# A change to a kernel

A Trainium2 kernel in raw Bass. Each change is traced through the code before it is run; then its result is given, and at the end why.

## The inputs

From the reference program:

~~~python
kernel_name = 'mk_seq_postln_d2_jaxref_r8_128fe3'
~~~

The reference program's inputs, by name, type and shape:

~~~text
L0_attn_x: float32 [16, 256, 128]
L0_attn_Wqkv: float32 [128, 384]
L0_attn_Wproj: float32 [128, 128]
L0_attn_bproj: float32 [128]
L0_attn_q_scale: float32 [8]
L0_attn_k_scale: float32 [8]
L0_ffn_gate_w: float32 [16, 128]
L0_ffn_w1: float32 [16, 128, 512]
L0_ffn_w2: float32 [16, 512, 128]
L1_attn_Wq: float32 [128, 128]
L1_attn_Wk: float32 [128, 128]
L1_attn_Wv: float32 [128, 1024]
L1_attn_Wo: float32 [1024, 128]
L1_ffn_cn_w1: float32 [128, 128]
L1_ffn_cn_b1: float32 [128]
L1_ffn_cn_w2: float32 [128, 64]
L1_ffn_cn_b2: float32 [64]
L1_ffn_cn_w3: float32 [64, 32]
L1_ffn_cn_b3: float32 [32]
L1_ffn_cn_w4: float32 [32, 1]
L1_ffn_cn_b4: float32 [1]
L1_ffn_gc_w1: float32 [128, 64]
L1_ffn_gc_b1: float32 [64]
L1_ffn_gc_w2: float32 [64, 32]
L1_ffn_gc_b2: float32 [32]
L1_ffn_gc_w3: float32 [32, 1]
L1_ffn_gc_b3: float32 [1]
L1_ffn_adaptive_range: float32 [1]
~~~

## The kernel

This version passes the check below. Parts that the changes do not touch are left out, as marked.

~~~python
from contextlib import ExitStack
import concourse.bass as bass
from concourse import mybir
FP32 = mybir.dt.float32
BF16 = mybir.dt.bfloat16
I32 = mybir.dt.int32
U32 = mybir.dt.uint32
ALU = mybir.AluOpType
ACT = mybir.ActivationFunctionType
AX = mybir.AxisListType
P = 128
B, N, C = 16, 256, 128
NB = N // P
T = B * N
H, HD = 16, 8
DV = 64
PAIRS = H // 2
QUADS = H // 4
# ... lines 19 to 28 left out
        self.eng, self.sem, self.per_batch = eng, sem, per_batch
# ... lines 30 to 39 left out
def at_least(eng, sem, value):
    if not isinstance(value, int) or value > 0:
        eng.wait_ge(sem, value)
# ... lines 43 to 45 left out
    for sem, value in waits:
# ... lines 47 to 57 left out
def real(b):
    return not isinstance(b, int) or 0 <= b < B
# ... lines 60 to 75 left out
def constants(nc, k, gate_w, q_scale, k_scale):
    with ExitStack() as ctx:
        sb = lambda name, shape, dt: ctx.enter_context(nc.sbuf_tensor(name, shape, dt))
        sem = lambda name: ctx.enter_context(nc.semaphore(name))
# ... lines 80 to 90 left out
        def _(sp):
            sp.dma_start(gate_rows[:, :], gate_w).then_inc(loaded, 16)
            sp.dma_start(k["qks"][:, :], q_scale[None, :].broadcast_to([P, HD])).then_inc(loaded, 16)
            sp.dma_start(ks[:, :], k_scale[None, :].broadcast_to([P, HD])).then_inc(loaded, 16)
        @block.gpsimd
        def _(pool):
            pool.memset(k["ident"][:, :], 0.0).then_inc(filled, 1)
# ... lines 98 to 103 left out
            pool.affine_select(out=k["ident"][:, :], in_=k["ident"][:, :], compare_op=ALU.not_equal, fill=1.0,
# ... lines 105 to 113 left out
        def _(pe):
            pe.wait_ge(loaded, 48)
            pe.wait_ge(cut, 1)
            pe.transpose(gps[:, :], gate_rows[:, :], k["ident"][0:E, 0:E]).then_inc(gate_turned, 1)
        @block.vector
        def _(dve):
# ... lines 120 to 127 left out
            s.did(dve.tensor_copy(k["ident_bf"][:, :], k["ident"][:, :]))
# ... lines 129 to 143 left out
def l0_layer(nc, k, x, Wqkv, Wproj, bproj, w1, w2, x1_d, disp_d):
    SC = 4 * N
    CHUNKS = QUADS * NB
# ... lines 147 to 152 left out
    with ExitStack() as ctx:
        sb = lambda name, shape, dt: ctx.enter_context(nc.sbuf_tensor("l0_" + name, shape, dt))
        pb = lambda name, shape, dt: ctx.enter_context(nc.psum_tensor("l0_" + name, shape, dt))
        sem = lambda name: ctx.enter_context(nc.semaphore("l0_" + name))
        two = range(2)
# ... lines 158 to 174 left out
        vpad = [sb(f"vpad{i}", [P, NB, QUADS * VQ], FP32) for i in two]
        probs = [sb(f"probs{i}", [P, SC], FP32) for i in range(RING)]
        o_sb = sb("o_sb", [P, 2 * N], FP32)
        rden = sb("rden", [P, NB * H], FP32)
# ... lines 179 to 221 left out
        NORM, SPLIT, ATT, LN, POW, GATE, RANK = 17 + 2 * NB, 2, 2, 1 + 2 * NB + NB, 2, 6, 14
        CONTEXT_AT, GATES_AT = 1, 4
        STATS = 1 + 2 * NB
        V_OUT = NB
# ... lines 226 to 270 left out
        def _(pe):
            ident, ident_bf = k["ident"], k["ident_bf"]
# ... lines 273 to 300 left out
            def step(b, hb, p):
                o = 1 - p
                for c in range(CHUNKS):
                    if c < CHUNKS - 1 and real(b):
                        scores(b, p, c + 1)
                    if c == 6 and real(b + 2):
                        pe.wait_ge(norm_step, (b + 3) * NORM)
                        for n in range(2 * NB):
                            s, j = divmod(n, NB)
                            last = pe.transpose(ps_a[0][:, n * P:(n + 1) * P], qkn[p][:, j, s * C:(s + 1) * C], ident[:, :])
                        last.then_inc(qkT_ps, 1)
                    if c == 0 and real(b + 2):
# ... lines 313 to 315 left out
                        for j in range(NB):
                            last = pe.transpose(ps_a[0][:, j * P:(j + 1) * P], xin[p][:, j, :], ident[:, :])
# ... lines 318 to 327 left out
                    if c == CONTEXT_AT and real(b - 1):
                        pe.wait_ge(o_out, b)
                        at_least(pe, rank_step, (b - 3) * RANK + 2)
                        for q in range(NB):
                            for t in range(2):
                                last = pe.transpose(ps_b[:, (2 * q + t) * P:(2 * q + t + 1) * P],
                                                    o_sb[:, t * N + q * P:t * N + (q + 1) * P], ident[:, :])
# ... lines 335 to 337 left out
                    if c == CONTEXT_AT + 1 and real(b - 1):
                        pe.wait_ge(att_step, b * ATT)
                        for j in range(NB):
                            last = pe.transpose(ps_b[:, j * P:(j + 1) * P], att[:, j * C:(j + 1) * C], ident[:, :])
# ... lines 342 to 350 left out
                    if c == GATES_AT and real(b - 2):
# ... lines 352 to 354 left out
                        for j in range(NB):
                            last = pe.transpose(ps_b[:, j * P:(j + 1) * P], x1[p][:, j, :], ident[:, :])
# ... lines 357 to 383 left out
        def _(act):
            act.dma_start(b_proj[:, :], bproj[None, :].broadcast_to([P, C])).then_inc(w_in, 16)
# ... lines 386 to 395 left out
            def step(b, hb, p):
                o = 1 - p
                for c in range(CHUNKS):
# ... lines 399 to 434 left out
                    if c == CHUNKS - 1 and real(b + 1):
# ... lines 436 to 439 left out
                        for j in range(NB):
                            dst = vpad[o][:, j, :].rearrange("p (q g w) -> p q g w", q=QUADS, w=VW)
                            act.activation(dst[:, :, 0:8:2, 0:HD],
                                           ps_a[1][:, j * C:(j + 1) * C].rearrange("p (q g w) -> p q g w", q=QUADS, w=HD),
# ... lines 444 to 446 left out
        def _(dve):
# ... lines 448 to 450 left out
            dve.tensor_copy(w_val[:, :].rearrange("p (q r w) -> p q r w", q=QUADS, r=2),
                            w_qkv[:, 2 * C:3 * C].rearrange("p (r q w) -> p q r w", q=QUADS, r=2)).then_inc(w_val_set, 1)
# ... lines 453 to 458 left out
            over = lambda a, n: a.unsqueeze(2).broadcast_to([P, a.shape[1], n])
            each = lambda a: a.unsqueeze(1).broadcast_to([P, NB, a.shape[1]])
# ... lines 461 to 513 left out
            def routes(b, hb, p):
                s = route
                slot, limit = picked[:, :, 0], picked[:, :, 1]
                s.did(dve.tensor_tensor(choices[:, :, :, :], slots[:, :, :, :],
                                        hot[:, :, :].unsqueeze(2).broadcast_to([P, NB, 2, E]), ALU.mult))
# ... lines 519 to 540 left out
            def step(b, hb, p):
                o = 1 - p
                if real(b - 1):
# ... lines 544 to 546 left out
                    s.did(dve.reciprocal(rden[:, :], ctxs[:, :, HD]))
                    s.wait()
                    at_least(dve, attT_ps, b - 1)
                    s.did(dve.tensor_tensor(att[:, :].rearrange("p (n w) -> p n w", w=HD), ctxs[:, :, 0:HD],
                                            over(rden[:, :], HD), ALU.mult))
# ... lines 552 to 565 left out
                if real(b + 2):
# ... lines 567 to 570 left out
                    for j in range(NB):
                        scale = nr_t[:, 2 * H * j:2 * H * (j + 1)].rearrange("p (s h) -> p s h", h=H // 2)
                        s.did(dve.tensor_tensor(qkn[p][:, j, :].rearrange("p (s w h) -> p s h w", s=4, h=H // 2),
                                                ps_a[j][:, 0:2 * C].rearrange("p (s h w) -> p s h w", s=4, w=HD),
                                                scale.unsqueeze(3).broadcast_to([P, 4, H // 2, HD]), ALU.mult))
                    s.wait()
                    for j in range(NB):
                        kn = qkn[p][:, j, C:2 * C].rearrange("p (r w h) -> p r w h", r=2, h=H // 2)
                        s.did(dve.tensor_tensor(kn, kn, k["qks"][:, :].unsqueeze(1).unsqueeze(3).broadcast_to([P, 2, HD, H // 2]),
# ... lines 580 to 615 left out
        def _(pool):
# ... lines 617 to 621 left out
            for i in two:
                ones = vpad[i][:, :, :].rearrange("p j (q g w) -> p (j q) g w", q=QUADS, w=VW)[:, :, 0:8:2, HD]
                pool.memset(ones, 1.0).then_inc(v_ones, 1)
            def step(b, hb, p):
                o = 1 - p
                if real(b):
# ... lines 628 to 630 left out
                    pool.tensor_tensor(xr[p][:, :, :], xr[p][:, :, :],
                                       b_proj[:, :].unsqueeze(1).broadcast_to([P, NB, C]), ALU.add).then_inc(xr_step, 1)
# ... lines 633 to 650 left out
def second_layer_weights(sb):
    C2, C4 = C // 2, C // 4
    return {
        "w_qk_in": sb("w_qk_in", [P, 2 * C], FP32), "w_v": sb("w_v", [P, H * DV], FP32),
        "w_o": sb("w_o", [P, PAIRS, C], FP32),
        "sums": sb("sums", [P, QUADS, 32], FP32),
# ... lines 657 to 664 left out
def load_second_layer(pool, k, a, cleared, loaded):
    load = lambda dst, src: pool.dma_start(dst, src).then_inc(loaded, 16)
    column, repeated = (lambda v: v.unsqueeze(1)), (lambda v: v[None, :].broadcast_to([P, 1]))
# ... lines 668 to 673 left out
    for j in range(QUADS):
        pool.memset(k["sums"][:, j, j:32:QUADS], 1.0).then_inc(cleared, 1)
# ... lines 676 to 678 left out
    for u, half in enumerate(a["L1_attn_Wo"].rearrange("(u i d) c -> u d i c", u=2, d=DV)):
        load(k["w_o"][u * DV:(u + 1) * DV, :, :], half)
# ... lines 681 to 698 left out
    pool.wait_ge(cleared, 3 + QUADS)
def experts(nc, k, a, disp_d, eout_d):
    TILES = [(t, min(P, CAP - t)) for t in range(0, CAP, P)]
    FULL = CAP // P
    with ExitStack() as ctx:
        sb = lambda name, shape, dt: ctx.enter_context(nc.sbuf_tensor("ex_" + name, shape, dt))
        pb = lambda name, shape, dt: ctx.enter_context(nc.psum_tensor("ex_" + name, shape, dt))
        sem = lambda name: ctx.enter_context(nc.semaphore("ex_" + name))
        two = range(2)
# ... lines 708 to 721 left out
        real = lambda e: not isinstance(e, int) or 0 <= e < E
# ... lines 723 to 751 left out
        def _(pe):
            def step(e, he, q):
# ... lines 754 to 766 left out
                if real(e + 2):
                    pe.wait_ge(xe_in[p], (half(2) + 1) * LOADS)
                    at_least(pe, xeT_sb, e + 2)
                    for t, n in TILES:
                        last = pe.transpose(ps_x[:, t:t + n], xe[p][0:n, t // P, :], k["ident"][0:n, 0:n])
# ... lines 772 to 814 left out
def second_layer(nc, k, rden_d, x1_d, eout_d, out):
    PRE = 8
    CYCLES, HALVES, GROUPS, GB = 3, 2, 4, 4
    RUNS = CYCLES * HALVES
    W = GB * P
    HB = GROUPS * GB
# ... lines 821 to 824 left out
    with ExitStack() as ctx:
        sb = lambda name, shape, dt: ctx.enter_context(nc.sbuf_tensor("l1_" + name, shape, dt))
        pb = lambda name, shape, dt: ctx.enter_context(nc.psum_tensor("l1_" + name, shape, dt))
        sem = lambda name: ctx.enter_context(nc.semaphore("l1_" + name))
        two = range(2)
# ... lines 830 to 843 left out
        rest = sb("rest", [P, 2 * N], FP32)
        q_ring, k_ring = k["q_ring"], k["k_ring"]
        all_values = sb("values", [P, 2, NB, H * DV], FP32)
        values = [all_values[:, i, :, :] for i in two]
        neg_max = sb("neg_max", [P, 3, 2, 2, 4], BF16)
        max_rows = [sb(f"max_rows{i}", [8, N], BF16) for i in two]
        all_probs = sb("probs", [P, P_RING, 2, 2 * N], FP32)
        probs = [all_probs[:, i, :, :] for i in range(P_RING)]
        ctxs = [sb(f"ctx{i}", [P, PAIRS, N], FP32) for i in two]
        rden = sb("rden", [P, N], FP32)
        rrep = sb("rrep", [P, 2, QUADS, N], FP32)
        y3 = sb("y3", [P, NB, C], FP32)
        by_key = pb("by_key", [P, 2, 512], FP32)
        by_query = pb("by_query", [P, 2, 512], FP32)
        ps_c = pb("ps_c", [P, 2, N], FP32)
        ps_v = pb("ps_v", [P, 512], FP32)
        ps_d = pb("ps_d", [P, 512], FP32)
        ps_m = pb("ps_m", [P, 512], FP32)
        w_turned = sem("w_turned")
        index_set, fetched, xa_in = sem("index_set"), [sem(f"fetched{i}") for i in two], [sem(f"xa_in{i}") for i in two]
        x2_step, pow2, pow3, x3_step = (sem(n) for n in ("x2_step", "pow2", "pow3", "x3_step"))
        xT_ps, xT_sb, qk_ps, hi_sb, split_step, lo_sb = (sem(n) for n in ("xT_ps", "xT_sb", "qk_ps", "hi_sb", "split_step", "lo_sb"))
        stacks_in = [sem(f"stacks_in{i}") for i in range(RINGS)]
        v_ps, v_sb = sem("v_ps"), sem("v_sb")
        query_ps, max_done, combined, rows_ps, rows_sb = (sem(n) for n in ("query_ps", "max_done", "combined", "rows_ps", "rows_sb"))
        rows_in = [sem(f"rows_in{i}") for i in two]
        key_ps, p_sb, masked, ctx_ps, ctx_sb, sum_ps = (sem(n) for n in ("key_ps", "p_sb", "masked", "ctx_ps", "ctx_sb", "sum_ps"))
        rden_sb, rden_out, rrep_in, divided, wo_ps = (sem(n) for n in ("rden_sb", "rden_out", "rrep_in", "divided", "wo_ps"))
        x3 = k["x3"]
        cur = k["w_both"][:, :, :, :].rearrange("p i k (b c) -> p (i k b) c", c=C)
        twisted = all_probs[:, :, :, :].rearrange("p i u (b c) -> p (i u b) c", c=C)
        result = all_values[:, :, :, :].rearrange("p i j (b c) -> p (i j b) c", c=C)
# ... lines 876 to 881 stand in the diff
        h2 = [sb(f"h2_{i}", [P, W], FP32) for i in two]
        h3 = sb("h3", [P, W], FP32)
        tanh_t = sb("tanh_t", [P, HB], FP32)
        coupling = sb("coupling", [P, CYCLES, ALL], FP32)
        product = sb("product", [P, HB], FP32)
        context_sum = sb("context_sum", [P, HALVES, BATCHES], FP32)
        gh1, gh2 = sb("gh1", [F2, BATCHES], FP32), sb("gh2", [F3, BATCHES], FP32)
        tanh_g = sb("tanh_g", [P, BATCHES], FP32)
        base = sb("base", [P, HALVES, BATCHES], FP32)
        crossed = sb("crossed", [P, 2, ALL], FP32)
        straight = sb("straight", [P, 2, ALL], FP32)
        both, squares = sb("both", [P, 2, HB], FP32), sb("squares", [P, 2, HB], FP32)
        moments = sb("moments", [P, 2, ALL], FP32)
        mean_t, mean_sq = sb("mean_t", [P, ALL], FP32), sb("mean_sq", [P, ALL], FP32)
        var, rstd = sb("var", [P, HB], FP32), sb("rstd", [P, HB], FP32)
        factors, shift = sb("factors", [P, 2, ALL], FP32), sb("shift", [P, ALL], FP32)
        ps_t = [by_query[:, i, :] for i in two]
        ps_1 = [ps_m[:, :], by_key[:, 0, :]]
        ps_2 = [by_key[:, 1, :], ps_c[:, :, :].rearrange("p e n -> p (e n)")]
        ps_3, ps_z = ps_d[:, :], ps_d[:, 0:HB]
        ps_g = [ps_d[:, 0:BATCHES], ps_v[:, 0:BATCHES]]
        t_ps, x3T_sb, h1_ps, h1_sb = (sem(n) for n in ("t_ps", "x3T_sb", "h1_ps", "h1_sb"))
        h2_ps, h2_sb, h3_ps, h3_sb, z_ps, tanh_sb = (sem(n) for n in ("h2_ps", "h2_sb", "h3_ps", "h3_sb", "z_ps", "tanh_sb"))
        setup, summed, g_ps, g_sb, base_set = (sem(n) for n in ("setup", "summed", "g_ps", "g_sb", "base_set"))
        twisted_set, moment_step, couple_step = (sem(n) for n in ("twisted_set", "moment_step", "couple_step"))
# ... lines 907 to 912 stand in the diff
        ACT_BLOCKS = 3
        block = ctx.enter_context(nc.Block())
        turned = ps_m[0:8, :].bitcast(BF16)[:, 0:N]
        X2, X3, SPLIT, POW, V_OUT = 4 * NB, 1 + 3 * NB, 2, 2, 2 * NB
        ring_full = lambda b: (b // RINGS + 1) * 16 * SLOT_LOADS
        def rows(dram, b):
            return dram[b * N:(b + 1) * N, :].rearrange("(j p) c -> p j c", p=P)
        def steps(step):
            for b in range(-4, B + 2):
                step(b)
        @block.sync
        def _(sp):
            def rows_to_stack(b, half):
                sp.wait_ge(rows_sb, b * 2 + half + 1)
                for u in two:
                    row = 64 * u + 63
# ... lines 929 to 935 stand in the diff
                    at_least(sp, divided, (b - 1) * QUADS)
                    src = rden_d[b % 2].rearrange("(u e r) n -> u e r n", u=2, e=2)
                    for u in two:
                        sp.dma_start(rrep[u * DV:(u + 1) * DV, :, :, :],
                                     src[u, :, 0:QUADS, :].unsqueeze(0).broadcast_to([DV, 2, QUADS, N])).then_inc(rrep_in, 16)
                if real(b + 4):
                    at_least(sp, x2_step, (b + 2) * X2 + NB)
                    sp.dma_start(xa[b % 2][:, :, :], rows(x1_d, b + 4)).then_inc(xa_in[b % 2], 16)
                if real(b + 2):
                    i = (b + 2) % RINGS
                    at_least(sp, key_ps, (b + 3 - RINGS) * PRE)
                    sp.wait_ge(hi_sb, b + 3)
                    load_slots(sp, 0, parts[b % 2], q_ring[i], k_ring[i], stacks_in[i])
                    sp.wait_ge(split_step, (b + 3) * SPLIT)
                    load_slots(sp, 1, parts[b % 2], q_ring[i], k_ring[i], stacks_in[i])
                    sp.wait_ge(lo_sb, b + 3)
                    load_slots(sp, 2, parts[b % 2], q_ring[i], k_ring[i], stacks_in[i])
                if real(b + 1):
                    rows_to_stack(b + 1, 0)
                    rows_to_stack(b + 1, 1)
            steps(step)
            for g in range(HALVES * GROUPS):
                sp.wait_ge(normed[g], 1)
                sp.dma_start(out[g * W:(g + 1) * W, :].rearrange("(j p) c -> p j c", p=P),
                             result[:, g * GB:(g + 1) * GB, :]).then_inc(stored, 16)
            sp.wait_ge(stored, 16 * HALVES * GROUPS)
        @block.tensor
        def _(pe):
            ident, ident_bf = k["ident"], k["ident_bf"]
            pe.wait_ge(w_turned, 1)
            def x_by_channel(b):
                if real(b):
                    pe.wait_ge(x2_step, (b + 1) * X2)
                    at_least(pe, rows_sb, b * 2 - 2)
                    for j in range(NB):
                        last = pe.transpose(ps_m[:, j * P:(j + 1) * P], x2[b % X2_RING][:, j, :], ident[:, :])
# ... lines 972 to 979 left out
            def values_of(b, n):
                if real(b):
                    j, half = divmod(n, 2)
                    if n == 0:
                        at_least(pe, x3_step, (b - 3) * X3 + 1)
# ... lines 985 to 988 left out
            def scores_by_query(b, c):
                if real(b):
# ... lines 991 to 994 left out
                    for u in two:
                        r = slice(64 * u, 64 * u + 64)
                        pe.matmul(by_query[0:64, u, P:3 * P], ident_bf[r, r], k["corner"][r, :],
                                  start=True, stop=False, skip_group_check=True)
                    for u in two:
                        r = slice(64 - 64 * u, 128 - 64 * u)
                        later = by_query[64:128, u, P:3 * P].rearrange("p (a k) -> p a k", k=P)[:, :, 64:P]
                        pe.matmul(later, ident_bf[r, r], k["corner"][r, :].rearrange("p (a k) -> p a k", k=P)[:, :, 0:64],
                                  start=True, stop=False, skip_group_check=True)
                    for u in two:
                        r = slice(64 * u, 64 * u + 63)
                        pe.matmul(by_query[:, u, 0:2 * P], q_ring[i][r, c, P:N], k_ring[i][r, c, :],
                                  start=False, stop=False, skip_group_check=True)
                    for u in two:
                        r = slice(64 * u, 64 * u + 63)
                        last = pe.matmul(by_query[:, u, 2 * P:3 * P], q_ring[i][r, c, 0:P], k_ring[i][r, c, 0:P],
# ... lines 1011 to 1038 left out
                                         start=True, stop=True)
                    last.then_inc(key_ps, 1)
            def context(b, c):
                if real(b):
                    if c == 0:
                        pe.wait_ge(v_sb, (b + 1) * V_OUT)
                    if c % 2 == 0:
                        at_least(pe, ctx_sb, b * QUADS + c // 2)
                    pe.wait_ge(masked, b * PRE + c + 1)
                    pr = probs[c % P_RING]
                    for kb, first, q0 in ((0, 0, 0), (1, N, P)):
                        for u in two:
                            h = PRE * u + c
                            last = pe.matmul(ps_c[u * DV:(u + 1) * DV, c % 2, q0:N],
                                             values[b % 2][:, kb, h * DV:(h + 1) * DV],
                                             pr[:, u, first:first + N - q0], start=kb == 0, stop=kb == 1)
                    if c % 2:
                        last.then_inc(ctx_ps, 1)
            def denominators(b, j):
                if real(b):
                    if j == 0:
                        at_least(pe, rden_sb, b)
                    for kb, first, q0 in ((0, 0, 0), (1, N, P)):
                        for g in range(4):
                            u, e = divmod(g, 2)
                            last = pe.matmul(ps_d[32 * g:32 * g + 32, q0:N], sums[:, j, :],
                                             probs[(2 * j + e) % P_RING][:, u, first:first + N - q0],
                                             start=j == 0 and kb == 0, stop=j == QUADS - 1 and kb == 1)
                    last.then_inc(sum_ps, 1)
            def project(b, j):
                if real(b):
                    if j == 0:
                        pe.wait_ge(v_sb, min(b + 3, B) * V_OUT)
                        if b < B - 1:
                            pe.wait_ge(divided, (b + 1) * QUADS)
                    for i in range(PAIRS):
                        if j == 0 and b == B - 1 and i % 2 == 0:
                            pe.wait_ge(divided, b * QUADS + i // 2 + 1)
                        last = pe.matmul(ps_v[:, j * C:(j + 1) * C], ctxs[b % 2][:, i, j * P:(j + 1) * P], w_o[:, i, :],
                                         start=i == 0, stop=i == PAIRS - 1)
                    if j == NB - 1:
                        last.then_inc(wo_ps, 1)
            def step(b):
                x_by_channel(b + 2)
                scores_by_key(b, 2)
                context(b, 0)
                scores_by_query(b + 1, 1)
                scores_by_key(b, 3)
                context(b, 1)
                denominators(b, 0)
                queries_keys(b + 2)
                scores_by_query(b + 1, 2)
                scores_by_key(b, 4)
                context(b, 2)
                values_of(b + 1, 0)
                scores_by_query(b + 1, 3)
                scores_by_key(b, 5)
                context(b, 3)
                denominators(b, 1)
                values_of(b + 1, 1)
                scores_by_query(b + 1, 4)
                scores_by_key(b, 6)
                context(b, 4)
                maxima_by_head(b + 1, 0)
                values_of(b + 1, 2)
                scores_by_query(b + 1, 5)
                scores_by_key(b, 7)
                context(b, 5)
                denominators(b, 2)
                values_of(b + 1, 3)
                scores_by_query(b + 1, 6)
                scores_by_key(b + 1, 0)
                context(b, 6)
                project(b - 1, 0)
                scores_by_query(b + 1, 7)
                scores_by_key(b + 1, 1)
                context(b, 7)
                denominators(b, 3)
# ... lines 1117 to 1127 stand in the diff
                at_least(pe, x3T_sb, n * GROUPS + g - 1)
                for j in range(GB):
                    last = pe.transpose(ps_t[g % 2][:, j * P:(j + 1) * P], src[:, s * HB + g * GB + j, :], ident[:, :])
                last.then_inc(t_ps, 1)
            def layer1(n, g):
                pe.wait_ge(x3T_sb, n * GROUPS + g + 1)
                if n == 0 and g == 0:
                    pe.wait_ge(rows_sb, B * 2)
                elif n == 0 and g == 1:
                    pe.wait_ge(p_sb, B * PRE)
                at_least(pe, h1_sb, n * GROUPS + g - 1)
                pe.matmul(ps_1[g % 2], w1[:, :], x3T[g][:, :], start=True, stop=True).then_inc(h1_ps, 1)
            def layer2(n, i):
                pe.wait_ge(h1_sb, n * GROUPS + 2 * i + 2)
                if n == 0 and i == 1:
                    pe.wait_ge(ctx_sb, B * QUADS)
                at_least(pe, h2_sb, (n - 1) * 2 + i + 1)
                for u in two:
                    last = pe.matmul(ps_2[i][u * F2:(u + 1) * F2, :], w2[:, :], h1[2 * i + u][:, :], start=True, stop=True)
                last.then_inc(h2_ps, 1)
            def layer3(n):
                pe.wait_ge(h2_sb, n * 2 + 2)
                if n == 0:
                    pe.wait_ge(g_sb, G)
                at_least(pe, tanh_sb, n)
                for i in two:
                    last = pe.matmul(ps_3[i * F2:(i + 1) * F2, :], w3[:, :], h2[i][:, :], start=True, stop=True)
                last.then_inc(h3_ps, 1)
            def layer4(n):
                pe.wait_ge(h3_sb, n + 1)
                for j in range(GB):
                    last = pe.matmul(ps_z[:, j:HB:GB], h3[:, j * P:(j + 1) * P], w4[:, :], start=True, stop=True)
                last.then_inc(z_ps, 1)
            def global_layer(s, i):
                if i == 0:
                    pe.wait_ge(summed, (s + 1) * GROUPS)
                    if s == 0:
                        pe.wait_ge(setup, SETUP)
                        pe.wait_ge(rden_sb, B)
                    pe.matmul(ps_g[s][0:F2, :], g1[:, :], context_sum[:, s, :], start=True, stop=True).then_inc(g_ps, 1)
                else:
                    pe.wait_ge(g_sb, s * G + i)
                    if i == 1:
                        pe.matmul(ps_g[s][0:F3, :], g2[:, :], gh1[:, :], start=True, stop=True).then_inc(g_ps, 1)
                    else:
                        pe.matmul(ps_g[s], g3_rep[:, :], gh2[:, :], start=True, stop=True).then_inc(g_ps, 1)
            def last_step():
                b = B - 1
                scores_by_key(b, 2)
                context(b, 0)
                scores_by_key(b, 3)
                context(b, 1)
                denominators(b, 0)
                turn(0, 0)
                scores_by_key(b, 4)
                context(b, 2)
                scores_by_key(b, 5)
                context(b, 3)
                denominators(b, 1)
                turn(0, 1)
                scores_by_key(b, 6)
                context(b, 4)
                layer1(0, 0)
                scores_by_key(b, 7)
                context(b, 5)
                denominators(b, 2)
                turn(0, 2)
                context(b, 6)
                turn(0, 3)
                context(b, 7)
                denominators(b, 3)
# ... lines 1199 to 1206 stand in the diff
                project(B - 2, 1)
                global_layer(0, 2)
            def second_run():
                layer2(0, 1)
# ... lines 1211 to 1224 stand in the diff
                layer2(n - 1, 1)
                turn(n, 0)
                if n == HALVES:
                    global_layer(1, 0)
                turn(n, 1)
                layer3(n - 1)
                if n == HALVES:
                    global_layer(1, 1)
                layer1(n, 0)
                turn(n, 2)
                if n == HALVES:
                    global_layer(1, 2)
                layer4(n - 1)
                layer1(n, 1)
                turn(n, 3)
                layer1(n, 2)
                layer2(n, 0)
                layer1(n, 3)
            for b in range(-4, B - 1):
                step(b)
            last_step()
            first_run()
            second_run()
            for n in range(HALVES, RUNS):
                run(n)
            layer2(RUNS - 1, 1)
            layer3(RUNS - 1)
            layer4(RUNS - 1)
        @block.scalar
        def _(act):
            def exponential(b, c):
                if real(b):
                    act.wait_ge(key_ps, b * PRE + c + 1)
                    at_least(act, sum_ps, b * QUADS + c // 2 - P_RING // 2 + 1)
# ... lines 1259 to 1270 left out
            def values_out(b, n):
                if real(b):
                    j, half = divmod(n, 2)
                    act.wait_ge(v_ps, b * V_OUT + n + 1)
                    if n == 0:
                        at_least(act, ctx_ps, (b - 1) * QUADS)
                    act.activation(values[b % 2][:, j, half * 512:(half + 1) * 512], ps_v[:, :], ACT.Copy).then_inc(v_sb, 1)
            def context_out(b, j):
                if real(b):
                    act.wait_ge(ctx_ps, b * QUADS + j + 1)
# ... lines 1281 to 1308 left out
            def gelu1(n, g):
                act.wait_ge(h1_ps, n * GROUPS + g + 1)
# ... lines 1311 to 1333 left out
            def copy_out(n, g):
                act.wait_ge(t_ps, n * GROUPS + g + 1)
                at_least(act, h1_ps, (n - 1) * GROUPS + g + 1)
                if 0 < n <= HALVES:
                    act.wait_ge(summed, (n - 1) * GROUPS + g + 1)
                act.activation(x3T[g][:, :], ps_t[g % 2], ACT.Copy).then_inc(x3T_sb, 1)
# ... lines 1340 to 1412 left out
            for g in range(ACT_LATE, GROUPS):
                scale_last(0, g, range(GB))
            for g in range(GROUPS):
# ... lines 1416 to 1418 left out
        def _(dve):
            dve.tensor_copy(w_qk[:, :].rearrange("p (s r c h) -> p (s r) c h", s=2, r=2, h=8),
                            w_qk_in[:, :].rearrange("p (s r h c) -> p (s r) c h", s=2, r=2, c=HD)).then_inc(w_turned, 1)
            added, layer3, split = Steps(dve, x2_step, X2), Steps(dve, x3_step, X3), Steps(dve, split_step, SPLIT)
# ... lines 1423 to 1447 left out
                if real(b):
                    at_least(dve, xT_ps, b - X2_RING + 1)
                    normalise(added, y2, mv2[:, :, :], rstd2[:, :], pow2, b, x2[b % X2_RING])
            def add_attention(b):
                if real(b):
                    s = layer3.batch(b)
                    at_least(dve, x3_step, b * X3)
                    dve.wait_ge(wo_ps, b + 1)
                    s.did(dve.tensor_tensor(y3[:, :, :], ps_v[:, 0:N].rearrange("p (j c) -> p j c", j=NB),
                                            x2[b % X2_RING][:, :, :], ALU.add))
                    statistics(s, y3, stats3, mv3(b), pow3, b)
            def third_input(b):
                if real(b):
                    normalise(layer3, y3, mv3(b), rstd3(b), pow3, b, k["x3"][:, b * NB:(b + 1) * NB, :])
            def maxima(b, c):
                if real(b):
                    half, h = divmod(c, 4)
                    dve.wait_ge(query_ps, b * PRE + c + 1)
                    if h == 0:
                        at_least(dve, rows_ps, (b - 1) * 2 + half + 1)
                    dve.tensor_reduce(neg_max[:, :, half, :, h].rearrange("p a u -> p u a"),
                                      by_query[:, :, 0:3 * P].rearrange("p u (a q) -> p u a q", a=3),
                                      AX.X, ALU.max, negate=True).then_inc(max_done, 1)
                    if h == 3:
                        dve.wait_ge(max_done, b * PRE + c + 1)
                        dve.tensor_tensor(neg_max[:, 0, half, :, :], neg_max[:, 0, half, :, :], neg_max[:, 1, half, :, :],
                                          ALU.min).then_inc(combined, 1)
            def reciprocals(b):
                if real(b):
                    dve.wait_ge(sum_ps, (b + 1) * QUADS)
                    at_least(dve, rden_out, b * 16)
                    dve.reciprocal(rden[:, :], ps_d[:, 0:N]).then_inc(rden_sb, 1)
# ... lines 1480 to 1488 stand in the diff
                    dve.wait_ge(hi_sb, b + 1)
                    at_least(dve, lo_sb, b)
                    s.did(dve.tensor_tensor(rest[:, :], ps_m[:, :], parts[b % 2][:, 0, :], ALU.subtract))
                    s.wait()
                    s.did(dve.tensor_copy(parts[b % 2][:, 1, :], rest[:, :]))
                    s.end()
            def step(b):
                reciprocals(b - 1)
                add_attention(b - 2)
                maxima(b + 1, 1)
                add_expert(b + 3)
                maxima(b + 1, 2)
                third_input(b - 2)
                lower_parts(b + 2)
                maxima(b + 1, 3)
                second_input(b + 3)
                maxima(b + 1, 4)
                divide(b - 1, 0)
                divide(b - 1, 1)
                maxima(b + 1, 5)
                divide(b - 1, 2)
                divide(b - 1, 3)
                maxima(b + 1, 6)
                maxima(b + 1, 7)
                maxima(b + 2, 0)
            moment = Steps(dve, moment_step, GROUPS + 3)
            def of_half(s):
                return slice(s * HB, (s + 1) * HB)
            def set_up():
                dve.tensor_copy(g3_rep[:, :], g3[:, :].broadcast_to([F3, P])).then_inc(setup, 1)
                dve.tensor_scalar(b4[:, :], b4[:, :], 0.5, None, ALU.mult).then_inc(setup, 1)
                dve.tensor_scalar(gb3[:, :], gb3[:, :], 0.5, None, ALU.mult).then_inc(setup, 1)
# ... lines 1521 to 1526 stand in the diff
                dve.tensor_tensor(moments[:, 0, :], mean_sq[:, :], k["mv3"][:, :, 1], ALU.mult).then_inc(setup, 1)
                dve.wait_ge(setup, SETUP + MOMENTS)
            def token_sums(s, g):
                dve.wait_ge(x3T_sb, s * GROUPS + g + 1)
                dve.tensor_reduce(context_sum[:, s, 2 * g:2 * g + 2], x3T[g][:, :].rearrange("p (b n) -> p b n", n=N),
                                  AX.X, ALU.add).then_inc(summed, 1)
            def global_part(s):
                dve.wait_ge(g_sb, (s + 1) * G)
                dve.tensor_scalar(base[:, s, :], tanh_g[:, :], spread_g[:, :], 0.1, ALU.mult, ALU.add).then_inc(base_set, 1)
            def twisted_moments(s):
                m = moment.batch(s)
                for g in range(GROUPS):
                    blocks = slice(s * HB + g * GB, s * HB + (g + 1) * GB)
                    m.did(dve.tensor_reduce(mean_t[:, blocks], twisted[:, blocks, :], AX.X, ALU.add))
                m.wait()
                m.did(dve.tensor_scalar(mean_t[:, of_half(s)], mean_t[:, of_half(s)], 1.0 / C, None, ALU.mult))
                m.wait()
                m.did(dve.tensor_tensor(mean_sq[:, of_half(s)], mean_t[:, of_half(s)], mean_t[:, of_half(s)], ALU.mult))
                m.wait()
                m.did(dve.tensor_tensor(moments[:, 1, of_half(s)], moments[:, 0, of_half(s)], mean_sq[:, of_half(s)], ALU.subtract))
                m.end()
            def couple(n):
                s, cycle = n % HALVES, n // HALVES
                if cycle == 0:
                    dve.wait_ge(base_set, n + 1)
                dve.wait_ge(tanh_sb, n + 1)
                dve.scalar_tensor_tensor(coupling[:, cycle, of_half(s)].rearrange("p (b j) -> p b j", j=NB),
                                         tanh_t[:, :].rearrange("p (b j) -> p b j", j=NB), spread_t[:, :],
                                         base[:, s, :].unsqueeze(2).broadcast_to([P, BATCHES, NB]),
                                         ALU.mult, ALU.add).then_inc(couple_step, 1)
                dve.wait_ge(couple_step, n + 1)
            def move_first(n, g):
                dve.wait_ge(twisted_set, n * GROUPS + g + 1)
# ... lines 1560 to 1564 left out
            def move_second(n):
# ... lines 1566 to 1573 left out
                for g in range(GROUPS):
                    dve.wait_ge(scaled, s * GROUPS + g + 1)
# ... lines 1576 to 1583 left out
            def variances(s):
                half = of_half(s)
                f = Steps(dve, var_step, VAR).batch(s)
                twice = lambda a: a.unsqueeze(1).broadcast_to([P, 2, HB])
# ... lines 1588 to 1596 left out
                f.end()
            def last_factors(s, part, roots, steps):
                blocks, here = slice(s * HB + part.start, s * HB + part.stop), part
                n = part.stop - part.start
                dve.wait_ge(root_set, roots)
                dve.tensor_tensor(factors[:, :, blocks], both[:, :, here],
                                  rstd[:, here].unsqueeze(1).broadcast_to([P, 2, n]), ALU.mult).then_inc(factor_step, 1)
                dve.wait_ge(factor_step, steps + 1)
                dve.scalar_tensor_tensor(shift[:, blocks], factors[:, 1, blocks], -1.0, mean_t[:, blocks], ALU.mult, ALU.mult)\
                   .then_inc(factor_step, 1)
            def last_move(s, g):
                if s == 0:
                    if g < ACT_LATE:
                        dve.wait_ge(by_pool, g + 1)
                    else:
                        dve.wait_ge(by_act, g - ACT_LATE + 1)
                else:
                    dve.wait_ge(by_act, GROUPS - ACT_LATE + g + 1)
                    dve.wait_ge(by_pool, ACT_LATE + g + 1)
                for j in range(GB):
                    t = s * HB + g * GB + j
                    last = dve.scalar_tensor_tensor(result[:, t, :], twisted[:, t, :], factors[:, 1, t:t + 1], result[:, t, :],
                                                    ALU.mult, ALU.add)
                last.then_inc(normed[s * GROUPS + g], 1)
            def last_step():
                reciprocals(B - 2)
                add_attention(B - 3)
                third_input(B - 3)
                set_up()
                for g in range(GROUPS):
                    token_sums(0, g)
                reciprocals(B - 1)
# ... lines 1629 to 1648 stand in the diff
                global_part(1)
# ... lines 1650 to 1655 stand in the diff
            first_runs()
            for n in (2, 3):
                couple(n)
                move_second(n)
                twisted_moments(n % HALVES)
            couple(4)
            variances(0)
            last_factors(0, slice(0, HB), 1, 0)
            for g in range(ACT_LATE):
                last_move(0, g)
            couple(5)
            variances(1)
            for g in range(ACT_LATE, GROUPS):
                last_move(0, g)
            for g in range(GROUPS):
                last_factors(1, slice(g * GB, (g + 1) * GB), 2 + g, 2 + 2 * g)
                if g > 0:
                    last_move(1, g - 1)
            last_move(1, GROUPS - 1)
        @block.gpsimd
        def _(pool):
            def root(pow_sem, step_sem, done, mv, veps, rstd, b):
                if real(b):
                    pool.wait_ge(step_sem, done)
                    pool.tensor_scalar(veps[:, :], mv[:, :, 1], EPS_LN, None, ALU.add).then_inc(pow_sem, 1)
                    pool.wait_ge(pow_sem, b * POW + 1)
                    pool.tensor_tensor(rstd, veps[:, :], k["minus_half"][:, 0:NB], ALU.pow).then_inc(pow_sem, 1)
            def mask(b, c):
                if real(b):
                    pool.wait_ge(p_sb, b * PRE + c + 1)
                    corners = probs[c % P_RING][:, :, :].rearrange("p u (a q) -> p (u a) q", q=N)[:, :, 0:P]
                    pool.affine_select(out=corners, in_=corners, compare_op=ALU.is_ge, fill=0.0, base=0,
# ... lines 1688 to 1702 left out
            def step(b):
                mask(b, 2)
                root(pow3, x3_step, (b - 2) * X3 + 1 + 2 * NB, mv3(b - 2), veps3, rstd3(b - 2), b - 2)
# ... lines 1706 to 1715 left out
            def twist(group):
                blocks = slice(group * GB, (group + 1) * GB)
                x, to = (t[:, blocks, :].rearrange("p b (q w) -> p b q w", w=Q) for t in (x3, twisted))
                if group == 0:
                    pool.wait_ge(sum_ps, B * QUADS)
                pool.wait_ge(x3_step, 2 * (group + 1) * X3)
                pool.tensor_copy(to[:, :, 0:4:3, :], x[:, :, 2:0:-1, :])
                pool.tensor_scalar(to[:, :, 1:3, :], x[:, :, 3::-3, :], -1.0, None, ALU.mult).then_inc(twisted_set, 1)
            def scale_second(s, g):
                blocks = slice(s * HB + g * GB, s * HB + (g + 1) * GB)
                pool.wait_ge(alpha_set, s * 4 + 3)
                pool.tensor_tensor(cur[:, blocks, :], x3[:, blocks, :],
                                   crossed[:, 1, blocks].unsqueeze(2).broadcast_to([P, GB, C]), ALU.mult).then_inc(scaled, 1)
            def last_root(s, part):
                pool.wait_ge(var_step, (s + 1) * VAR)
                pool.tensor_tensor(rstd[:, part], var[:, part],
                                   k["minus_half"][:, 0:1].broadcast_to([P, part.stop - part.start]), ALU.pow).then_inc(root_set, 1)
# ... lines 1733 to 1741 left out
            for group in range(HALVES * GROUPS - 1):
                twist(group)
            root(pow3, x3_step, (B - 2) * X3 + 1 + 2 * NB, mv3(B - 2), veps3, rstd3(B - 2), B - 2)
            root(pow3, x3_step, (B - 1) * X3 + 1 + 2 * NB, mv3(B - 1), veps3, rstd3(B - 1), B - 1)
            twist(HALVES * GROUPS - 1)
            for s in two:
                for g in range(GROUPS):
# ... lines 1749 to 1752 left out
            for g in range(GROUPS):
# ... lines 1754 to 1756 left out
            scale_last(1, GROUPS - 1, range(ACT_BLOCKS, GB))
def program(nc, a, out, debug=None):
# ... lines 1759 to 1764 left out
    with ExitStack() as ctx:
        sb = lambda name, shape, dt: ctx.enter_context(nc.sbuf_tensor(name, shape, dt))
        k = {
            "ident": sb("ident", [P, P], FP32), "ident_bf": sb("ident_bf", [P, P], BF16),
# ... lines 1769 to 1813 left out
~~~

## The check

Each version is built for the chip and then run in the instruction-level simulator with its race detector on. The run must end, and the outputs must be finite and agree with the reference within bounds. A version can fail by a data race, a semaphore race, a deadlock, NaN or inf, wrong values, a read of memory that it has not written, or a refusal by the build. The simulator fills memory that was never written with NaN and refuses most reads of bytes that still belong to an earlier tile.

## Change 1, to the kernel above

~~~diff
--- before.py
+++ after.py
@@ -876,6 +876,7 @@
         (w1, w2, w3, w4), (b1, b2, b3, b4) = k["cn_w"], k["cn_b"]
         (g1, g2, g3), (gb1, gb2, gb3), spread = k["gc_w"], k["gc_b"], k["spread"]
         g3_rep = sb("g3_rep", [F3, P], FP32)
+        of_pair = sb("of_pair", [P, QUADS, 2, P], FP32)
         spread_g, spread_t = sb("spread_g", [P, 1], FP32), sb("spread_t", [P, 1], FP32)
         x3T = [sb(f"x3T{i}", [P, W], FP32) for i in range(GROUPS)]
         h1 = [sb(f"h1_{i}", [P, W], FP32) for i in range(GROUPS)]
@@ -907,6 +908,7 @@
         alpha_set, scaled, moved = (sem(n) for n in ("alpha_set", "scaled", "moved"))
         var_step, root_set, factor_step = sem("var_step"), sem("root_set"), sem("factor_step")
         by_act, by_pool = sem("by_act"), sem("by_pool")
+        of_pair_set, spread_ps = sem("of_pair_set"), sem("spread_ps")
         normed, stored = [sem(f"normed{i}") for i in range(HALVES * GROUPS)], sem("stored")
         SETUP, MOMENTS, G, VAR = 5, 2, 3, 5
         ACT_LATE = 2
@@ -929,7 +931,7 @@
                     sp.dma_start(q_ring[b % RINGS][row:row + 1, 4 * half:4 * half + 4, :],
                                  max_rows[half][4 * u:4 * u + 4, :]).then_inc(rows_in[half], 16)
             def step(b):
-                if real(b - 1):
+                if real(b - 1) and b < B:
                     sp.wait_ge(rden_sb, b)
                     sp.dma_start(rden_d[b % 2], rden[:, :]).then_inc(rden_out, 16)
                     sp.wait_ge(rden_out, b * 16)
@@ -1117,11 +1119,21 @@
                 project(b - 1, 1)
                 maxima_by_head(b + 1, 1)
                 scores_by_query(b + 2, 0)
+            def spread_reciprocals(j):
+                if j == 0:
+                    pe.wait_ge(of_pair_set, QUADS * 2)
+                    pe.wait_ge(rden_sb, B)
+                    pe.wait_ge(x3T_sb, GROUPS)
+                at_least(pe, divided, (B - 1) * QUADS + j - 1)
+                for e in two:
+                    last = pe.matmul(by_query[:, j % 2, e * N:(e + 1) * N], of_pair[:, j, e, :], rden[:, :], start=True, stop=True)
+                last.then_inc(spread_ps, 1)
             def turn(n, g):
                 src, s = (x3 if n < HALVES else cur), n % HALVES
                 if n == 0:
                     pe.wait_ge(max_done, B * PRE)
                 elif n == 1:
+                    pe.wait_ge(divided, B * QUADS)
                     pe.wait_ge(x3_step, (B // 2 + 2 * g + 2) * X3)
                 else:
                     pe.wait_ge(moved, (n - 2) * GROUPS + g + 1)
@@ -1199,8 +1211,12 @@
             def first_run():
                 layer1(0, 1)
                 layer1(0, 2)
+                spread_reciprocals(0)
+                spread_reciprocals(1)
                 layer2(0, 0)
                 layer1(0, 3)
+                spread_reciprocals(2)
+                spread_reciprocals(3)
                 global_layer(0, 0)
                 project(B - 2, 0)
                 global_layer(0, 1)
@@ -1211,14 +1227,14 @@
                 turn(1, 0)
                 turn(1, 1)
                 layer3(0)
+                project(B - 1, 0)
+                project(B - 1, 1)
                 layer1(1, 0)
                 turn(1, 2)
                 layer4(0)
                 layer1(1, 1)
                 layer1(1, 2)
                 layer2(1, 0)
-                project(B - 1, 0)
-                project(B - 1, 1)
                 turn(1, 3)
                 layer1(1, 3)
             def run(n):
@@ -1480,9 +1496,14 @@
             def divide(b, j):
                 if real(b):
                     dve.wait_ge(ctx_sb, b * QUADS + j + 1)
-                    dve.wait_ge(rrep_in, (b + 1) * 32)
+                    if b < B - 1:
+                        dve.wait_ge(rrep_in, (b + 1) * 32)
+                        spread_out = rrep[:, :, j, :]
+                    else:
+                        dve.wait_ge(spread_ps, j + 1)
+                        spread_out = by_query[:, j % 2, :].rearrange("p (e n) -> p e n", e=2)
                     dve.tensor_tensor(ctxs[b % 2][:, 2 * j:2 * j + 2, :], ctxs[b % 2][:, 2 * j:2 * j + 2, :],
-                                      rrep[:, :, j, :], ALU.mult).then_inc(divided, 1)
+                                      spread_out, ALU.mult).then_inc(divided, 1)
             def lower_parts(b):
                 if real(b):
                     s = split.batch(b)
@@ -1521,6 +1542,11 @@
                 dve.tensor_scalar(spread_g[:, :], spread[:, :], 0.7, None, ALU.mult).then_inc(setup, 1)
                 dve.tensor_scalar(spread_t[:, :], spread[:, :], 0.3, None, ALU.mult).then_inc(setup, 1)
                 dve.wait_ge(setup, SETUP)
+            def pick_rows():
+                for j in range(QUADS):
+                    for e in two:
+                        dve.tensor_copy(of_pair[:, j, e, :].rearrange("p (u d) -> p u d", u=2),
+                                        k["ident"][:, 32 * e + j:P:64].unsqueeze(2).broadcast_to([P, 2, DV])).then_inc(of_pair_set, 1)
             def mean_squares():
                 dve.tensor_tensor(mean_sq[:, :], k["rstd3"][:, :], k["rstd3"][:, :], ALU.mult).then_inc(setup, 1)
                 dve.wait_ge(setup, SETUP + 1)
@@ -1629,20 +1655,20 @@
                 for j in range(QUADS):
                     divide(B - 2, j)
             def first_runs():
+                for j in range(QUADS):
+                    divide(B - 1, j)
                 add_attention(B - 2)
                 third_input(B - 2)
                 global_part(0)
                 token_sums(1, 0)
                 token_sums(1, 1)
+                add_attention(B - 1)
                 couple(0)
+                third_input(B - 1)
                 move_first(0, 0)
-                for j in range(QUADS):
-                    divide(B - 1, j)
                 move_first(0, 1)
                 token_sums(1, 2)
-                add_attention(B - 1)
                 move_first(0, 2)
-                third_input(B - 1)
                 move_first(0, 3)
                 mean_squares()
                 token_sums(1, 3)
@@ -1650,6 +1676,7 @@
                 couple(1)
                 for g in range(GROUPS):
                     move_first(1, g)
+            pick_rows()
             for b in range(-4, B - 1):
                 step(b)
             last_step()
~~~

### Trace

1. The hunks, in order.
   - `of_pair`: new SBUF tensor [128, 4, 2, 128] FP32, 4096 bytes per partition.
   - Semaphores `of_pair_set` and `spread_ps` are added.
   - SP `step`: the `rden_d` round trip is cut off at `b < B`, touching `rden_sb`, `rden_out`, `divided`, `rrep_in`.
   - PE: `spread_reciprocals(j)` multiplies `of_pair` by `rden` into `by_query[:, j % 2, :]`; `turn(1, g)` gains `pe.wait_ge(divided, B * QUADS)`.
   - PE `first_run`: four spread calls are inserted.
   - PE `second_run`: `project(B - 1, 0/1)` moves to just after `layer3(0)`, touching `ps_v`, `wo_ps`.
   - DVE `divide`: batch 15 reads `by_query` instead of `rrep`.
   - DVE `pick_rows` fills `of_pair`.
   - DVE `first_runs`: `divide(B - 1, j)` moves to the front; `add_attention(B - 1)` and `third_input(B - 1)` move up.
   - DVE: `pick_rows()` is called before the main loop.

2. Selection values. `k["ident"][:, 32 * e + j:P:64]` gives two columns, 32e+j and 32e+j+64, broadcast to [128, 2, 64]. So `of_pair[k, j, e, 64u+d]` is 1 only at k = 64u+32e+j. A matmul computes lhsT.T @ rhs, so output row 64u+d is `rden` row 64u+32e+j. The old path split `rden_d` as "(u e r) n" with r = 32 and took `src[u, :, 0:QUADS, :]`: the same row. For j=3, e=1, u=1 both give row 99. Every `ps_d` row is written: for each g, `ps_d[32 * g:32 * g + 32, ...]` with ones at j, j+4, ... of 32. No zero times inf arises from an unwritten row, so the values agree.

3. `of_pair` readiness. `pick_rows` makes 4·2 = 8 increments; PE waits `of_pair_set` for `QUADS * 2` = 8. `ident` was filled in the separate `constants` function, and DVE there already reads it for `ident_bf`. Semaphore and name match. The SBUF total cannot be formed from the printed lines; growth is 4 KiB.

4. Operand legality. The matmul has K=128, M=128, N=256, FP32, with two column halves filling one 2 KiB bank. The second `start=True` clears bits of the bank, not data, and the first half is already complete. The new `divide` has one SBUF and one PSUM input, [128, 2, 256] each; the Trainium skill's PSUM page permits one PSUM tensor input to VectorE. Legal.

5. Does `by_query` clash with the turns or with itself? `ps_t` is those two banks. `spread_reciprocals(0)` waits `x3T_sb` for 4, which covers ACT's copies of all four `turn(0, g)`. j=2 reuses bank 0 after `divided` >= 60+1, so `divide(15, 0)` is done; j=3 waits 62. `turn(1, 0)` waits 64. Closed by those waits.

6. Does the cut SP trip starve a wait? SP now runs b = 1..15, giving `rden_out` 240 and `rrep_in` 480. `reciprocals(15)` waits `rden_out` 240; `divide(14, j)` waits `rrep_in` 480. Both are reached. PE reads `rden` after `rden_sb` >= 16, and nothing overwrites it later.

7. Deadlock at the spreads? `spread_reciprocals(0)` needs `rden_sb` 16: `reciprocals(15)` waits `sum_ps` 64, produced by the `denominators(15, 3)` that ends `last_step`. It needs `divided` 59, from `divide(14, 2)`, which follows `reciprocals(15)` on DVE and needs `rrep_in` 480 and `ctx_sb` 59, not the spreads. `spread_reciprocals(3)` needs `divide(15, 1)`, which needs `ctx_sb` 62; `context(15, 6)` has already demanded `ctx_sb` 63 on PE. `turn(1, 0)` needs `divide(15, 3)`, hence `ctx_sb` 64, and `layer2(0, 1)` just before it already waits for that. No printed cycle.

8. Deadlock at the moved projection? `add_attention(15)` on DVE waits `wo_ps` 16, from `project(15, 1)`. Before that PE needs `turn(1, 1)` (`x3_step` 12·X3, batch 11) and `layer3(0)` (`g_sb` 3, `h2_sb` 2). DVE before it needs `token_sums(1, 1)`, i.e. `x3T_sb` 6 from `turn(1, 1)`. PE's steps come before the projection, so no printed cycle is met.

9. Who protects `ps_v` now? `project(14, ...)` writes `ps_v[:, 0:256]` and increments `wo_ps` to 15. `add_attention(14)` waits `wo_ps` 15 and reads `ps_v[:, 0:N]`. `project(15, 0)` then writes `ps_v[:, 0:128]` with `start=True`. Its waits are `v_sb` 64 and, for even i, `divided` 61 to 64. Before the change DVE ran `add_attention(B - 2)` first in `first_runs` and the `divide(B - 1, j)` later, so `divided` 61 implied that the read was past. Now the four divides come first and `add_attention(B - 2)` after them. `divided` = 64 is reached with the read not yet issued.

10. Can another wait order it? Going back on PE from `project(15, 0)`:
   - `layer3(0)`: `h2_sb` 2 and `g_sb` 3, from ACT.
   - `turn(1, 1)`: `divided` 64, `x3_step` 12·X3, `x3T_sb` 4. Batch 14's statistics sum is counted at 14·X3+1, well above.
   - `turn(1, 0)`: `x3_step` 10·X3.
   - `layer2(0, 1)`: `h1_sb` 4, `ctx_sb` 64.
   - `global_layer(0, 2)`: `g_sb` 2.

   The stronger `x3_step` waits, 14·X3 in `turn(1, 2)` and 16·X3 in `turn(1, 3)`, come after the projection; even 14·X3 is below the count left by `add_attention(14)`'s first instruction. DVE's next signals after that read, such as `base_set` and `summed` 5, are not waited for here by PE. Some ACT code is left out; the printed `copy_out` for n=1 waits `summed` 1 to 4, from `token_sums(0, g)`, which precede the divides.

11. Contrast in steady state: `project(14)` waits `divided` 60, and `divide(14, j)` on DVE follows `add_attention(13)`. There the count does cover the `ps_v` read, so the idiom depends on exactly the order that the change reversed.

12. The second half, `project(15, 1)`, is exposed the same way. `ps_g[1]` also lies in `ps_v`, but `global_layer(1, 0)` waits `summed` 8, and `token_sums(1, 3)` follows `add_attention(15)`: ordered.

13. Weighing: arithmetic, the new buffer, `by_query` reuse and the counts close. The fault is `project(B - 1, 0)` overwriting `ps_v` on PE with no printed wait ordering it after DVE's `add_attention(B - 2)` read of the same bank. The DVE read may well come earlier in time, since turns and `layer3` stand between, but nothing shown orders it. The forecast is a data race in PSUM, with an unseen ACT wait the main chance of escape.

Verdict before the run: it fails with a data race (chance of passing: 20 in 100).

### Result

The version failed with a data race.

~~~text
PsumBankConflict: PSUM bank conflict (core 0): PE WRITE(l1_ps_v) and the earlier DVE READ(l1_ps_v) both use PSUM bank 5, partitions 0-31, and nothing orders them: the earlier instruction is DVE instruction #1417 and engine PE is only synchronized with DVE instructions through #1416.
Prior Instruction I-12748 : DVE TensorTensor wait:S[l1_wo_ps]>=15 out=[dt.float32@l1_y3_set:[[256, 128], [1, 256]]] in=[dt.float32@l1_ps_v_set:[[512, 128], [1, 256]], dt.float32@l1_x2_6_set:[[256, 128], [1, 256]]] op=AluOpType.add  update:S[l1_x3_step]++1
Current Instruction I-10198 :  PE Matmult wait:S[l1_divided]>=61 out=[dt.float32@l1_ps_v_set:[[512, 128], [1, 128]]] in=[dt.float32@w_o_set:[[1024, 128], [1, 128]], dt.float32@l1_ctx1_set:[[2048, 128], [1, 128]]] start_tensor_calc=True stop_tensor_calc=False tile_size=(128, 128) tile_position=(0, 0) 
~~~

## Trying a fix

Steps 9 and 10 found this: the DVE read is `add_attention(B - 2)` behind `l1_wo_ps` 15, the PE write `project(B - 1, 0)` behind `l1_divided` 61. DVE #1416 fits the divide just before read #1417. The projection needs the read's own signal, `x3_step` at 14·7+1 = 99.

~~~diff
--- before.py
+++ after.py
@@ -1074,4 +1074,6 @@
                         if b < B - 1:
                             pe.wait_ge(divided, (b + 1) * QUADS)
+                        else:
+                            pe.wait_ge(x3_step, (b - 1) * X3 + 1)
                     for i in range(PAIRS):
                         if j == 0 and b == B - 1 and i % 2 == 0:
~~~

The first instruction of `add_attention(14)` raises `x3_step` to 99 once it has read `ps_v`, so both halves of `project(15, ...)` now follow it. On DVE it needs the four divides and `wo_ps` 15, all supplied by PE before this wait, so no cycle appears among printed lines. `values_of` waits on the same kind of count. The main risk is a second conflict hidden behind the first, or the order of left-out ACT code. Chance of passing: 86 in 100.

The patched version passed the check.

The run confirms that the `x3_step` wait removes the conflict and that no cycle follows; it was not run on a chip. The patch cures the fault for both halves of `project(B - 1, ...)`, keeps the whole change, and gives up only PE running past that point before the read. The forecast's "all supplied by PE" is false: the divides run on DVE and also wait for `ctx_sb`, which ACT raises in lines left out.

## Why change 1 failed

The deciding rule is that a wait covers another engine's read only if its count comes from that read or is ordered after it. In the passing kernel `first_runs` issued `add_attention(B - 2)` before the `divide(B - 1, j)` loop, so the divides' counts protected `ps_v`.

The Trainium skill's PSUM page says the hardware does not arbitrate a TensorE write against a VectorE read of one bank and quadrant, so a chip is exposed too.

The trace in hindsight. The forecast was right, and by the true cause: steps 9 and 10 decided it. Recounted for step 10, `turn(1, 1)` waits for 12·7 = 84, and `turn(1, 2)`'s 14·7 = 98 comes after the projection and would still be one short of the read's 99. Step 10 left unseen ACT waits open; the message settles that against the change. The patched version's pass supports the closures of steps 5 to 8 in the simulator. The exposure in step 12 is the same fault, and the wait at `j == 0` covers it.

To carry over. When instructions are reordered on one engine, recheck each wait elsewhere that used a later instruction's semaphore to imply that an earlier read or write was finished. Here moving the divides ahead of `add_attention(B - 2)` stripped `divided` of its cover for `ps_v`.
